# Whole pre-norm transformer layer in raw Bass: on-chip setup, stacked bf16-split causal attention, routed low-rank FFN and hand-counted semaphores across five engines

A Trainium2 kernel in raw Bass, reviewed for correctness before it was run.

## The reference

~~~python
import numpy as np
import jax
import jax.numpy as jnp
def _softmax(x, axis=-1):
    return jax.nn.softmax(x, axis=axis)
def _gelu(x):
    return jax.nn.gelu(x, approximate=True)
def _silu(x):
    return jax.nn.silu(x)
def _sigmoid(x):
    return jax.nn.sigmoid(x)
def _layernorm(x, axis=-1, eps=1e-05):
    m = jnp.mean(x, axis=axis, keepdims=True)
    v = jnp.var(x, axis=axis, keepdims=True)
    return (x - m) / jnp.sqrt(v + eps)
def _scatter_add(tgt, idx, src, axis=0):
    return tgt.at[idx].add(src)
def _segment_sum(src, seg, n):
    return jax.ops.segment_sum(src, seg, n)
kernel_name = 'mk_seq_preln_d1_jaxref_r8_2d3d94'
def setup_inputs(seed: int=0):
    np.random.seed(seed)
    _w = jnp.asarray
    def _L0_attn_setup():
        import jax, jax.numpy as jnp
        import numpy as np
        N_HEADS = 16
        ROPE_BASE = 10000.0
        def _rope_tables(seq_len, d_head, dtype):
            inv_freq = 1.0 / ROPE_BASE ** (jnp.arange(0, d_head, 2, dtype=jnp.float32) / d_head)
            t = jnp.arange(seq_len, dtype=jnp.float32)
            freqs = t[:, None] * inv_freq[None, :]
            return (jnp.cos(freqs).astype(dtype), jnp.sin(freqs).astype(dtype))
        def _apply_rope(x, cos, sin):
            half = x.shape[-1] // 2
            x1, x2 = (x[..., :half], x[..., half:])
            return jnp.concatenate([x1 * cos - x2 * sin, x2 * cos + x1 * sin], axis=-1)
        key = jax.random.key(seed)
        k1, k2, k3 = jax.random.split(key, 3)
        d_model = 128
        x = jax.random.normal(k1, (2, 256, d_model), dtype=jnp.float32)
        w_qkv = jax.random.normal(k2, (d_model, 3 * d_model), dtype=jnp.float32) * d_model ** (-0.5)
        w_out = jax.random.normal(k3, (d_model, d_model), dtype=jnp.float32) * d_model ** (-0.5)
        return {'x': x, 'w_qkv': w_qkv, 'w_out': w_out}
    _L0_attn_in = _L0_attn_setup()
    def _L0_ffn_setup():
        import jax, jax.numpy as jnp
        import numpy as np
        B, S, D = (8, 512, 128)
        E, R, K = (6, 16, 2)
        key = jax.random.key(seed)
        ks = jax.random.split(key, 9)
        sc = 0.02
        return {'x': jax.random.normal(ks[0], (B, S, D), jnp.float32), 'base_W': jax.random.normal(ks[1], (D, D), jnp.float32) * sc, 'base_b': jax.random.normal(ks[2], (D,), jnp.float32) * sc, 'shared_A': jax.random.normal(ks[3], (R, D), jnp.float32) * sc, 'shared_B': jax.random.normal(ks[4], (D, R), jnp.float32) * sc, 'routed_A': jax.random.normal(ks[5], (E, R, D), jnp.float32) * sc, 'routed_B': jax.random.normal(ks[6], (E, D, R), jnp.float32) * sc, 'router_W': jax.random.normal(ks[7], (E, D), jnp.float32) * sc, 'router_b': jax.random.normal(ks[8], (E,), jnp.float32) * sc}
    _L0_ffn_in = _L0_ffn_setup()
    _d = {'L0_attn_x': _L0_attn_in['x'], 'L0_attn_w_qkv': _L0_attn_in['w_qkv'], 'L0_attn_w_out': _L0_attn_in['w_out'], 'L0_ffn_base_W': _L0_ffn_in['base_W'], 'L0_ffn_base_b': _L0_ffn_in['base_b'], 'L0_ffn_shared_A': _L0_ffn_in['shared_A'], 'L0_ffn_shared_B': _L0_ffn_in['shared_B'], 'L0_ffn_routed_A': _L0_ffn_in['routed_A'], 'L0_ffn_routed_B': _L0_ffn_in['routed_B'], 'L0_ffn_router_W': _L0_ffn_in['router_W'], 'L0_ffn_router_b': _L0_ffn_in['router_b']}
    _x0 = _d['L0_attn_x']
    _d['L0_attn_x'] = jax.random.normal(jax.random.fold_in(jax.random.key(seed), 1), (1, 2048, 128), dtype=_x0.dtype)
    del _x0
    return _d
def reference(L0_attn_x, L0_attn_w_qkv, L0_attn_w_out, L0_ffn_base_W, L0_ffn_base_b, L0_ffn_shared_A, L0_ffn_shared_B, L0_ffn_routed_A, L0_ffn_routed_B, L0_ffn_router_W, L0_ffn_router_b):
    def _L0_attn_ref(x, w_qkv, w_out):
        import jax, jax.numpy as jnp
        import numpy as np
        N_HEADS = 16
        ROPE_BASE = 10000.0
        def _rope_tables(seq_len, d_head, dtype):
            inv_freq = 1.0 / ROPE_BASE ** (jnp.arange(0, d_head, 2, dtype=jnp.float32) / d_head)
            t = jnp.arange(seq_len, dtype=jnp.float32)
            freqs = t[:, None] * inv_freq[None, :]
            return (jnp.cos(freqs).astype(dtype), jnp.sin(freqs).astype(dtype))
        def _apply_rope(x, cos, sin):
            half = x.shape[-1] // 2
            x1, x2 = (x[..., :half], x[..., half:])
            return jnp.concatenate([x1 * cos - x2 * sin, x2 * cos + x1 * sin], axis=-1)
        B, S, D = x.shape
        H = N_HEADS
        dh = D // H
        scale = dh ** (-0.5)
        qkv = x @ w_qkv
        q, k, v = jnp.split(qkv, 3, axis=-1)
        def to_heads(t):
            return t.reshape(B, S, H, dh).transpose(0, 2, 1, 3)
        q, k, v = (to_heads(q), to_heads(k), to_heads(v))
        cos, sin = _rope_tables(S, dh, x.dtype)
        q = _apply_rope(q, cos, sin)
        k = _apply_rope(k, cos, sin)
        scores = jnp.einsum('bhqd,bhkd->bhqk', q, k) * scale
        causal = jnp.tril(jnp.ones((S, S), dtype=bool))
        scores = jnp.where(causal, scores, jnp.finfo(scores.dtype).min)
        attn = jax.nn.softmax(scores, axis=-1)
        out = jnp.einsum('bhqk,bhkd->bhqd', attn, v)
        out = out.transpose(0, 2, 1, 3).reshape(B, S, D)
        return out @ w_out
    def _L0_ffn_ref(x, base_W, base_b, shared_A, shared_B, routed_A, routed_B, router_W, router_b):
        import jax, jax.numpy as jnp
        import numpy as np
        B, S, D = (8, 512, 128)
        E, R, K = (6, 16, 2)
        base_out = jax.lax.stop_gradient(jnp.einsum('bsi,oi->bso', x, base_W) + base_b)
        shared_out = jnp.einsum('bsr,or->bso', jnp.einsum('bsi,ri->bsr', x, shared_A), shared_B)
        logits = jnp.einsum('bsi,ei->bse', x, router_W) + router_b
        gate = jax.nn.softmax(logits, axis=-1)
        topk_w, topk_i = jax.lax.top_k(gate, K)
        sparse_w = jnp.sum(jax.nn.one_hot(topk_i, E, dtype=gate.dtype) * topk_w[..., None], axis=-2)
        sparse_w = sparse_w / (jnp.sum(sparse_w, axis=-1, keepdims=True) + 1e-06)
        h = jnp.einsum('bsi,eri->bser', x, routed_A)
        routed_outs = jnp.einsum('bser,eor->bseo', h, routed_B)
        routed_out = jnp.einsum('bseo,bse->bso', routed_outs, sparse_w)
        return base_out + shared_out + routed_out
    x = L0_attn_x
    x = x + _L0_attn_ref(_layernorm(x, axis=-1), L0_attn_w_qkv, L0_attn_w_out)
    x = x + _L0_ffn_ref(_layernorm(x, axis=-1), L0_ffn_base_W, L0_ffn_base_b, L0_ffn_shared_A, L0_ffn_shared_B, L0_ffn_routed_A, L0_ffn_routed_B, L0_ffn_router_W, L0_ffn_router_b)
    return x
_drawn_inputs = setup_inputs
def setup_inputs(seed=0):
    import zlib
    import numpy as np
    out = dict(_drawn_inputs(seed))
    spreads = {}
    factors = {'L0_ffn_base_b': 2.956,
     'L0_ffn_shared_A': 3.329,
     'L0_ffn_shared_B': 3.351,
     'L0_ffn_routed_A': 4.586,
     'L0_ffn_routed_B': 4.614,
     'L0_ffn_router_W': 5.675,
     'L0_ffn_router_b': 8.0}
    for name, (base, spread) in spreads.items():
        noise = np.random.default_rng([zlib.crc32(name.encode()), seed]).standard_normal(out[name].shape)
        drawn = base * np.exp(spread * noise) if base else spread * noise
        out[name] = jnp.asarray(drawn.astype(out[name].dtype))
    for name, factor in factors.items():
        out[name] = (out[name] * factor).astype(out[name].dtype)
    return out
~~~

## The kernel

A first version; none has passed the check yet.

The kernel runs layernorm, 16-head causal attention with RoPE and a top-2 routed low-rank FFN for 2048 tokens in four 512-token chunks, all resident in SBUF. Queries and keys are split into three bf16 parts and stacked along partitions, so that one 64-row matmul per head recovers near-fp32 scores. Spare stacked rows hold ones for keys and zeros for queries, and they carry a row-maximum shift only when a bound on the scores demands it. Setup fills go to ScalarE while it is idle, and projections and FFN jobs are slotted between score units to keep TensorE busy.

~~~python
from contextlib import ExitStack
import concourse.bass as bass
import numpy as np
from concourse import mybir
F32 = mybir.dt.float32
BF16 = mybir.dt.bfloat16
I32 = mybir.dt.int32
ALU = mybir.AluOpType
ACT = mybir.ActivationFunctionType
AX = mybir.AxisListType
P = 128
S = 2048
D = 128
H = 16
DH = D // H
NP = H // 2
HALF = NP * DH // 2
CH = 512
NC = S // CH
TC = CH // P
NT = S // P
GH = 4
NG = H // GH
E, R = 6, 16
RD = R + E * R
SCALE = DH ** -0.5
EPS = 1e-5
BOUND = 60.0
MASKED = -3.0e38
ONE_ONE = float(np.array([0x3F803F80], np.uint32).view(np.float32)[0])
SLOTS = ((0, 0), (0, 1), (1, 0), (1, 1), (0, 2), (2, 0))
SHIFT = len(SLOTS)
SHIFT_ROWS = 3
SPAN = DH
SIDE = P // 2
K_ORDER = sorted((part, slot) for slot, (part, _) in enumerate(SLOTS))
Q_ORDER = sorted((part, slot) for slot, (_, part) in enumerate(SLOTS))
BY_POOL_K = (2,)
BY_POOL_Q = (2, 4)
NS = 3
NPB = 7
LAG = 5
def plan():
    units, blocks = [], []
    for c in range(NC):
        for g in range(NG):
            work = [("full", kt) for kt in range(4 * c + 1)] + [("ends", 4 * c + 1), ("mid", 4 * c + 2)]
            for n, (kind, kt) in enumerate(work):
                diagonal = kt >= 4 * c
                mine = []
                for pair in ((0, 1),) if kind == "mid" else ((0,), (1,)):
                    mine.append(len(units))
                    units.append(dict(c=c, g=g, kind=kind, kt=kt, pairs=pair, diagonal=diagonal, block=len(blocks)))
                blocks.append(dict(c=c, g=g, kind=kind, kt=kt, units=mine, first=n == 0,
                                   last=n == len(work) - 1, diagonal=diagonal))
    return units, blocks
UNITS, BLOCKS = plan()
MASKS_THROUGH = [sum(u["diagonal"] for u in UNITS[:n + 1]) for n in range(len(UNITS))]
FIRST_UNIT = [next(n for n, u in enumerate(UNITS) if u["c"] == c) for c in range(NC)]
def blocks_by_unit():
    due = {}
    for b, block in enumerate(BLOCKS):
        at = block["units"][-1] + LAG
        due.setdefault(min(at, FIRST_UNIT[1]) if block["c"] == 0 else at, []).append(b)
    return due
def pieces(unit_kind):
    return {"full": [(0, 0, CH, 0)],
            "ends": [(0, P, CH - P, 0), (2, CH - P, P, CH - P)],
            "mid": [(0, 2 * P, 2 * P, 0)]}[unit_kind]
SWAPPED_PRODUCTS = 2
FIRST_PROJECT = ("L", "T", "K", "KS", "KP", "Q", "QS", "QP", "B", "V")
PROJECT = ("L", "T", "K", "KS", "KP", "Q", "QS", "V", "QP", "B")
FINISH = ("N0", "N1", "N2", "N3", "A", "O", "M", "X", "R", "W", "U", "F")
NO_PRODUCT = ("L", "KP", "QP", "M", "W")
MAKES_INPUT = ("L", "QP", "M", "W")
EARLY_FINISH = FINISH[0:NG - 1]
WARM = {"N3": 3, "A": 4, "O": 3, "X": 22, "R": 3, "U": 19, "F": 3}
WARM_START = 18
WARM_PARTS = 7
PLACES = (
    (0, 4, 5, 6, 7, 8, 9, 9, 9, 15),
    (7, 7, 8, 12, 13, 18, 19, 25, 28, 29, 31, 33, 35, 36, 36, 42, 44, 50, 50, 51),
    (4, 10, 11, 12, 16, 20, 20, 26, 30, 31, 33, 35, 37, 40, 40, 47, 51, 56, 61, 68),
    (5, 7, 13, 19, 31, 34, 34, 48, 63, 65, 85, 92, 94, 102, 104),
)
def projections(c):
    return [(name, c) for name in (PROJECT if c else FIRST_PROJECT)
            if c < SWAPPED_PRODUCTS or name not in ("KS", "QS")]
def schedule():
    jobs = projections(0)
    first, at = len(jobs), {}
    for c, places in enumerate(PLACES):
        mine = (projections(c + 1) if c + 1 < NC else []) + [(name, c - 1) for name in FINISH if c]
        if c == NC - 1:
            mine += [(name, c) for name in EARLY_FINISH]
        assert len(mine) == len(places)
        for job, place in zip(mine, places):
            at.setdefault(FIRST_UNIT[c] + place, []).append(len(jobs))
            jobs.append(job)
    tail = list(range(len(jobs), len(jobs) + len(FINISH) - len(EARLY_FINISH)))
    jobs += [(name, NC - 1) for name in FINISH[len(EARLY_FINISH):]]
    return jobs, first, at, tail
JOBS, FIRST_JOBS, JOBS_AT, TAIL_JOBS = schedule()
IS_PRODUCT = [name not in NO_PRODUCT for name, _ in JOBS]
FEEDS = {max(m for m in range(n) if IS_PRODUCT[m] or JOBS[m][0] in MAKES_INPUT)
         for n in range(len(JOBS)) if IS_PRODUCT[n]}
PRODUCTS = [sum(IS_PRODUCT[:n + 1]) for n in range(len(JOBS))]
def build(nc, x, w_qkv, rope_c, rope_s, w_out, w_down, w_up, w_base, router_b, ident, head_sum,
          lower, future, out):
    x_t = x.rearrange("(n p) d -> p n d", p=P)
    out_t = out.rearrange("(n p) d -> p n d", p=P)
    with ExitStack() as ctx:
        def sb(name, shape, dt=F32):
            return ctx.enter_context(nc.sbuf_tensor(name, shape, dt))
        def sem(name):
            return ctx.enter_context(nc.semaphore(name))
        wqkv = sb("wqkv", [P, 5, D])
        wout = sb("wout", [P, D])
        wdown = sb("wdown", [P, RD + E])
        wup = sb("wup", [RD + 1, D])
        wbase = sb("wbase", [P, D])
        rbias = sb("rbias", [P, E])
        idf = sb("idf", [P, P])
        idb = sb("idb", [P, P], BF16)
        hsum = sb("hsum", [P, H])
        low = sb("low", [P, E, E])
        fut = sb("fut", [P, P])
        futb = sb("futb", [P, P], BF16)
        cosT = sb("cosT", [P, 2, CH])
        sinT = sb("sinT", [P, 2, CH])
        xs = sb("xs", [P, NT, D])
        kst = sb("kst", [P, NP, S], BF16)
        ones_pair = sb("ones_pair", [P, 1])
        qst = sb("qst", [P, NP, S], BF16)
        va = sb("va", [P, NT, H, DH + 1])
        pbuf = sb("pbuf", [P, NPB, 2 * CH])
        oT = sb("oT", [P, 2, NG, CH])
        xn = sb("xn", [P, TC, D])
        xnT = sb("xnT", [P, CH])
        rot = sb("rot", [P, 2, CH])
        rest = sb("rest", [P, 2, CH])
        parts = sb("parts", [P, 2, 3, CH], BF16)
        stats = sb("stats", [P, TC, 6])
        mv = sb("mv", [P, 2, TC, 2])
        var = sb("var", [P, 2, TC])
        rstd = sb("rstd", [P, 2, TC])
        sq = sb("sq", [P, 2, TC])
        absmax = sb("absmax", [P, 2])
        kmax = sb("kmax", [P, 1])
        bnd = sb("bnd", [P, 1])
        bmax = sb("bmax", [1, 1])
        flag = sb("flag", [1, NC], I32)
        rec = sb("rec", [P, TC, GH])
        att = sb("att", [P, TC, D])
        low_rank = sb("low_rank", [P, TC, P])
        lg = sb("lg", [P, TC, E])
        small = sb("small", [P, TC])
        chosen = sb("chosen", [P, TC])
        gate = sb("gate", [P, TC, E])
        above = sb("above", [P, TC, E, E])
        ties = sb("ties", [P, TC, E, E])
        rank = sb("rank", [P, TC, E])
        rmax = sb("rmax", [P, TC, H])
        mparts = sb("mparts", [P, TC, 2, SHIFT_ROWS, NP])
        mrest = sb("mrest", [P, TC, H])
        mbf = sb("mbf", [P, TC, H], BF16)
        mrow = sb("mrow", [2 * SHIFT_ROWS * NP, CH], BF16)
        ps = ctx.enter_context(nc.psum_tensor("ps", [P, NS, 2, CH], F32))
        po = ctx.enter_context(nc.psum_tensor("po", [P, CH], F32))
        pm = ctx.enter_context(nc.psum_tensor("pm", [P, CH], F32))
        def bank(n):
            name, c = JOBS[n]
            if c == 0 and name in ("K", "KS", "Q", "QS"):
                at = ("K", "KS", "Q", "QS").index(name)
                return ps[:, at // 2, at % 2, :]
            if n == TAIL_JOBS[-1]:
                return ps[:, 1, 0, :]
            return pm[:, :]
        def fed(n):
            if JOBS[n][1] == 0 and JOBS[n][0] in ("K", "KS", "Q", "QS"):
                return 2
            return PRODUCTS[n]
        x_in = [sem(f"x_in{c}") for c in range(NC)]
        rope_in = [sem(f"rope_in{c}") for c in range(NC)]
        ident_in, qkv_in, const_in, ffn_in = sem("ident_in"), sem("qkv_in"), sem("const_in"), sem("ffn_in")
        zeroed = sem("zeroed")
        filled = sem("filled")
        ones_set = sem("ones_set")
        warm_ready = sem("warm_ready")
        vec = sem("vec")
        parts_ready = sem("parts_ready")
        keys_in = [sem(f"keys_in{c}") for c in range(NC)]
        queries_in = [sem(f"queries_in{c}") for c in range(NC)]
        moments_ready = sem("moments_ready")
        rstd_ready = sem("rstd_ready")
        pool_steps = sem("pool_steps")
        keys_by_pool = sem("keys_by_pool")
        queries_by_pool = sem("queries_by_pool")
        v_ready = sem("v_ready")
        flag_ready = sem("flag_ready")
        job_fed = sem("job_fed")
        job_full = sem("job_full")
        scores_ready = sem("scores_ready")
        exp_ready = sem("exp_ready")
        masked = sem("masked")
        block_done = sem("block_done")
        o_free = sem("o_free")
        logits_ready = sem("logits_ready")
        logits_exp = sem("logits_exp")
        y_ready = sem("y_ready")
        stored = sem("stored")
        max_masks = [sem(f"max_masks{c}") for c in range(NC)]
        max_scores = [sem(f"max_scores{c}") for c in range(NC)]
        max_taken = [sem(f"max_taken{c}") for c in range(NC)]
        max_vec = [sem(f"max_vec{c}") for c in range(NC)]
        max_rows = [sem(f"max_rows{c}") for c in range(NC)]
        max_stacked = [sem(f"max_stacked{c}") for c in range(NC)]
        block = ctx.enter_context(nc.Block())
        def at_flag(engine, c):
            engine.wait_ge(flag_ready, c + 1)
            return engine.value_load(flag[0:1, c:c + 1], min_val=0, max_val=1)
        def norm_at(c):
            return 1 if c == 1 else 0
        def inverse_sqrt(engine, then, c):
            at = norm_at(c)
            v, r, s = var[:, at, :], rstd[:, at, :], sq[:, at, :]
            then(engine.tensor_scalar(v, mv[:, at, :, 1], EPS, None, ALU.add))
            then(engine.tensor_scalar(r.bitcast(I32), v.bitcast(I32), -0.5, float(0x5F3759DF), ALU.mult, ALU.add))
            for _ in range(3):
                then(engine.tensor_tensor(s, r, r, ALU.mult))
                if engine is nc.gpsimd:
                    then(engine.tensor_tensor(s, s, v, ALU.mult))
                    then(engine.tensor_scalar(s, s, -0.5, 1.5, ALU.mult, ALU.add))
                    then(engine.tensor_tensor(r, r, s, ALU.mult))
                else:
                    then(engine.scalar_tensor_tensor(s, s, -0.5, v, ALU.mult, ALU.mult))
                    then(engine.scalar_tensor_tensor(r, s, 1.5, r, ALU.add, ALU.mult))
        def side(stacked, e):
            return stacked[e * SIDE:(e + 1) * SIDE]
        def key_slot(r, c):
            return kst[r:P:SPAN, :, c * CH:(c + 1) * CH]
        def query_slot(r, c):
            return qst[r:P:SPAN, :, c * CH:(c + 1) * CH]
        def wait_for_keys(engine, c):
            if c == 0:
                engine.wait_ge(keys_in[0], 16 * (len(SLOTS) - len(BY_POOL_K)))
                engine.wait_ge(keys_by_pool, 16 * len(BY_POOL_K))
            else:
                engine.wait_ge(keys_in[c], 16 * len(SLOTS))
        def wait_for_queries(engine, c):
            if c == 0:
                engine.wait_ge(queries_in[0], 16 * (len(SLOTS) - len(BY_POOL_Q)))
                engine.wait_ge(queries_by_pool, 16 * len(BY_POOL_Q))
            else:
                engine.wait_ge(queries_in[c], 16 * len(SLOTS))
        @block.sync
        def _(sp):
            def load_chunk(c):
                cols = slice(c * CH, (c + 1) * CH)
                sp.dma_start(xs[:, c * TC:(c + 1) * TC, :], x_t[:, c * TC:(c + 1) * TC, :]).then_inc(x_in[c], 16)
                if c == 0:
                    sp.dma_start(idf[:, :], ident).then_inc(ident_in, 16)
                    sp.dma_start(wqkv[:, :, :], w_qkv).then_inc(qkv_in, 16)
                sp.dma_start(cosT[:, c % 2, :], rope_c[:, cols]).then_inc(rope_in[c], 16)
                sp.dma_start(sinT[:, c % 2, :], rope_s[:, cols]).then_inc(rope_in[c], 16)
            def stack(c):
                sp.wait_ge(filled, 2 * c + 2)
                for n, (part, r) in enumerate(K_ORDER):
                    if c or n not in BY_POOL_K:
                        sp.wait_ge(parts_ready, 6 * c + part + 1)
                        sp.dma_start(key_slot(r, c), parts[:, 0, part, :]).then_inc(keys_in[c], 16)
                for n, (part, r) in enumerate(Q_ORDER):
                    if c or n not in BY_POOL_Q:
                        sp.wait_ge(parts_ready, 6 * c + 3 + part + 1)
                        sp.dma_start(query_slot(r, c), parts[:, 1, part, :]).then_inc(queries_in[c], 16)
            def stack_maxima(c):
                with sp.If(at_flag(sp, c) > 0):
                    sp.wait_ge(max_rows[c], 1)
                    for e in range(2):
                        sp.dma_start(qst[e * SIDE + SHIFT:e * SIDE + SHIFT + SPAN * SHIFT_ROWS:SPAN, :, c * CH:(c + 1) * CH],
                                     mrow[e * SHIFT_ROWS * NP:(e + 1) * SHIFT_ROWS * NP, :]).then_inc(max_stacked[c], 16)
                    sp.wait_ge(max_stacked[c], 32)
            def store(c):
                sp.wait_ge(y_ready, c + 1)
                sp.dma_start(out_t[:, c * TC:(c + 1) * TC, :], xs[:, c * TC:(c + 1) * TC, :]).then_inc(stored, 16)
            load_chunk(0)
            load_chunk(1)
            for dst, src in ((hsum, head_sum), (fut, future)):
                sp.dma_start(dst[:, :], src).then_inc(const_in, 16)
            sp.dma_start(low[:, :, :], lower).then_inc(const_in, 16)
            stack(0)
            for dst, src in ((wout, w_out), (wdown, w_down), (wup, w_up), (wbase, w_base), (rbias, router_b)):
                sp.dma_start(dst[:, :], src).then_inc(ffn_in, 16)
            stack_maxima(0)
            for c in range(1, NC):
                stack(c)
                if 2 <= c + 1 < NC:
                    load_chunk(c + 1)
                if c >= 2:
                    store(c - 2)
                stack_maxima(c)
            store(NC - 2)
            store(NC - 1)
            sp.wait_ge(stored, 16 * NC)
        @block.gpsimd
        def _(pool):
            nc.gpsimd.memset(va[:, :, :, DH:DH + 1], 1.0).then_inc(zeroed, 1)
            steps = [0]
            def then(ins):
                steps[0] += 1
                ins.then_inc(pool_steps, 1)
                pool.wait_ge(pool_steps, steps[0])
            pool.wait_ge(moments_ready, 1)
            inverse_sqrt(nc.gpsimd, then, 1)
            nc.gpsimd.engine_nop().then_inc(rstd_ready, 1)
            pool.wait_ge(filled, 2)
            for n in BY_POOL_K:
                part, r = K_ORDER[n]
                pool.wait_ge(parts_ready, part + 1)
                nc.gpsimd.dma_start(key_slot(r, 0), parts[:, 0, part, :]).then_inc(keys_by_pool, 16)
            for n in BY_POOL_Q:
                part, r = Q_ORDER[n]
                pool.wait_ge(parts_ready, 3 + part + 1)
                nc.gpsimd.dma_start(query_slot(r, 0), parts[:, 1, part, :]).then_inc(queries_by_pool, 16)
            for u, unit in enumerate(UNITS):
                if not unit["diagonal"]:
                    continue
                pool.wait_ge(exp_ready, u + 1)
                buf = pbuf[:, u % NPB, :]
                if unit["kind"] == "mid":
                    edges = [buf.rearrange("p (h q) -> p h q", h=4)[:, :, 0:P]]
                else:
                    heads = buf.rearrange("p (h q) -> p h q", h=2)
                    edges = [heads[:, :, place:place + P] for _, _, _, place in pieces(unit["kind"])]
                for edge in edges:
                    ins = nc.gpsimd.affine_select(out=edge, in_=edge, compare_op=ALU.is_ge, fill=0.0, base=0,
                                                  pattern=[[0, edge.shape[1]], [1, P]], channel_multiplier=-1)
                ins.then_inc(masked, 1)
        @block.scalar
        def _(act):
            def fill(c):
                cols = slice(c * CH, (c + 1) * CH)
                shape = [P, NP, CH // 2]
                nc.scalar.copy(kst[:, :, cols].bitcast(F32), ones_pair[:, 0:1].unsqueeze(2).broadcast_to(shape)).then_inc(filled, 1)
                nc.scalar.copy(qst[:, :, cols].bitcast(F32), xnT[:, 0:1].unsqueeze(2).broadcast_to(shape)).then_inc(filled, 1)
            act.wait_ge(warm_ready, 1)
            act.wait_ge(ones_set, 1)
            for c in range(NC):
                fill(c)
            for u, unit in enumerate(UNITS):
                act.wait_ge(scores_ready, u + 1)
                if u >= NPB:
                    act.wait_ge(block_done, UNITS[u - NPB]["block"] + 1)
                nc.scalar.activation(pbuf[:, u % NPB, :], ps[:, u % NS, :, :].rearrange("p b q -> p (b q)"),
                                     ACT.Exp, scale=SCALE).then_inc(exp_ready, 1)
                for n in JOBS_AT.get(u, ()):
                    if JOBS[n][0] == "R":
                        act.wait_ge(logits_ready, JOBS[n][1] + 1)
                        nc.scalar.activation(gate[:, :, :], lg[:, :, :], ACT.Exp).then_inc(logits_exp, 1)
            act.wait_ge(logits_ready, NC)
            nc.scalar.activation(gate[:, :, :], lg[:, :, :], ACT.Exp).then_inc(logits_exp, 1)
        @block.vector
        def _(dve):
            steps = [0]
            def then(ins):
                steps[0] += 1
                ins.then_inc(vec, 1)
                dve.wait_ge(vec, steps[0])
            def moments(c, again=False):
                for t in range(TC):
                    ins = nc.vector.bn_stats(stats[:, t, :], xs[:, c * TC + t, :])
                then(ins)
                for t in range(TC):
                    ins = nc.vector.bn_aggr(mv[:, norm_at(c), t, :], stats[:, t, :])
                if c == 1 and not again:
                    ins.then_inc(moments_ready, 1)
                else:
                    then(ins)
            def layernorm(c, again=False):
                at = norm_at(c)
                if c == 1 and not again:
                    dve.wait_ge(rstd_ready, 1)
                else:
                    inverse_sqrt(nc.vector, then, c)
                for t in range(TC):
                    ins = nc.vector.tensor_scalar(xn[:, t, :], xs[:, c * TC + t, :], mv[:, at, t, 0:1], rstd[:, at, t:t + 1],
                                                  ALU.subtract, ALU.mult)
                then(ins)
            def evacuate(block_index):
                b = BLOCKS[block_index]
                dve.wait_ge(block_done, block_index + 1)
                nc.vector.tensor_copy(oT[:, b["c"] % 2, b["g"], :], po[:, :]).then_inc(o_free, 1)
            def rotate(which, c, product, swapped):
                if not swapped:
                    dve.wait_ge(rope_in[c], 32)
                    then(nc.vector.tensor_tensor(rot[:, which, :], product, cosT[:, c % 2, :], ALU.mult))
                if swapped:
                    then(nc.vector.tensor_tensor(rest[:, which, :], product, sinT[:, c % 2, :], ALU.mult))
                elif c >= SWAPPED_PRODUCTS:
                    for here in range(0, P, HALF):
                        there = here ^ HALF
                        ins = nc.vector.tensor_tensor(rest[there:there + HALF, which, :], product[here:here + HALF, :],
                                                      sinT[here:here + HALF, c % 2, :], ALU.mult)
                    then(ins)
            def split(which, c):
                then(nc.vector.tensor_tensor(rot[:, which, :], rot[:, which, :], rest[:, which, :], ALU.add))
                if c:
                    wait_for_keys(dve, c - 1)
                    wait_for_queries(dve, c - 1)
                whole, left, part = rot[:, which, :], rest[:, which, :], parts[:, which, :, :]
                done = 6 * c + 3 * which
                nc.vector.tensor_copy(part[:, 0, :], whole).then_inc(parts_ready, 1)
                dve.wait_ge(parts_ready, done + 1)
                then(nc.vector.tensor_tensor(left, whole, part[:, 0, :], ALU.subtract))
                nc.vector.tensor_copy(part[:, 1, :], left).then_inc(parts_ready, 1)
                dve.wait_ge(parts_ready, done + 2)
                nc.vector.tensor_tensor(part[:, 2, :], left, part[:, 1, :], ALU.subtract).then_inc(parts_ready, 1)
            def bound(c):
                then(nc.vector.tensor_reduce(absmax[:, :], rot[:, :, :], AX.X, ALU.max, apply_absolute_value=True))
                if c:
                    then(nc.vector.tensor_tensor(kmax[:, :], kmax[:, :], absmax[:, 0:1], ALU.max))
                else:
                    then(nc.vector.tensor_copy(kmax[:, :], absmax[:, 0:1]))
                then(nc.vector.tensor_tensor(bnd[:, :], absmax[:, 1:2], kmax[:, :], ALU.mult))
            def choose():
                shape = [P, TC, E, E]
                this, other = (gate[:, :, :].unsqueeze(3).broadcast_to(shape), gate[:, :, :].unsqueeze(2).broadcast_to(shape))
                per_token = small[:, :].unsqueeze(2).broadcast_to([P, TC, E])
                then(nc.vector.tensor_tensor(ties[:, :, :, :], other, this, ALU.is_equal))
                nc.vector.tensor_reduce(small[:, :], gate[:, :, :], AX.X, ALU.add)
                then(nc.vector.tensor_tensor(ties[:, :, :, :], ties[:, :, :, :],
                                             low[:, :, :].unsqueeze(1).broadcast_to(shape), ALU.mult))
                then(nc.vector.tensor_tensor(above[:, :, :, :], other, this, ALU.is_gt))
                then(nc.vector.tensor_tensor(above[:, :, :, :], above[:, :, :, :], ties[:, :, :, :], ALU.add))
                then(nc.vector.tensor_reduce(rank[:, :, :], above[:, :, :, :], AX.X, ALU.add))
                then(nc.vector.scalar_tensor_tensor(gate[:, :, :], rank[:, :, :], 1.5, gate[:, :, :], ALU.is_lt, ALU.mult))
                then(nc.vector.tensor_reduce(chosen[:, :], gate[:, :, :], AX.X, ALU.add))
                then(nc.vector.scalar_tensor_tensor(small[:, :], small[:, :], 1e-6, chosen[:, :], ALU.mult, ALU.add))
                then(nc.vector.reciprocal(small[:, :], small[:, :]))
                then(nc.vector.tensor_tensor(gate[:, :, :], gate[:, :, :], per_token, ALU.mult))
            def take(n):
                name, c = JOBS[n]
                if name not in NO_PRODUCT:
                    dve.wait_ge(job_full, PRODUCTS[n])
                tiles = slice(c * TC, (c + 1) * TC)
                product = bank(n)
                by_tile = product.rearrange("p (t d) -> p t d", t=TC)
                if name == "L":
                    if c != 1:
                        dve.wait_ge(x_in[c], 16)
                        moments(c)
                    layernorm(c)
                elif name in ("T", "A", "X"):
                    then(nc.vector.tensor_copy(xnT[:, :], product))
                elif name in ("K", "KS", "Q", "QS"):
                    which = 0 if name[0] == "K" else 1
                    rotate(which, c, product, len(name) == 2)
                elif name == "KP":
                    split(0, c)
                elif name == "QP":
                    split(1, c)
                    bound(c)
                elif name == "V":
                    nc.vector.tensor_copy(va[:, tiles, :, 0:DH],
                                          product.rearrange("p (t h d) -> p t h d", t=TC, h=H)).then_inc(v_ready, 1)
                    dve.wait_ge(v_ready, c + 1)
                elif name == "B":
                    then(nc.vector.tensor_reduce(bmax[:, :], product[0:1, 0:H], AX.X, ALU.max))
                    nc.vector.tensor_scalar(flag[0:1, c:c + 1], bmax[:, :], BOUND / SCALE, None,
                                            ALU.is_gt).then_inc(flag_ready, 1)
                elif name[0] == "N":
                    g = int(name[1])
                    heads = product.rearrange("p (t j r) -> p t j r", t=TC, j=GH)
                    then(nc.vector.reciprocal(rec[:, :, :], heads[:, :, :, DH]))
                    then(nc.vector.tensor_tensor(
                        att[:, :, g * GH * DH:(g + 1) * GH * DH].rearrange("p t (j d) -> p t j d", j=GH),
                        heads[:, :, :, 0:DH], rec[:, :, :].unsqueeze(3).broadcast_to([P, TC, GH, DH]), ALU.mult))
                elif name == "O":
                    then(nc.vector.tensor_tensor(xs[:, tiles, :], by_tile, xs[:, tiles, :], ALU.add))
                elif name == "M":
                    moments(c, again=True)
                    layernorm(c, again=True)
                elif name == "R":
                    dve.wait_ge(ffn_in, 16 * 5)
                    then(nc.vector.tensor_tensor(lg[:, :, :], by_tile[:, :, RD:RD + E],
                                                 rbias[:, :].unsqueeze(1).broadcast_to([P, TC, E]), ALU.add))
                    then(nc.vector.tensor_reduce(small[:, :], lg[:, :, :], AX.X, ALU.max))
                    nc.vector.tensor_tensor(lg[:, :, :], lg[:, :, :], small[:, :].unsqueeze(2).broadcast_to([P, TC, E]),
                                            ALU.subtract).then_inc(logits_ready, 1)
                    then(nc.vector.tensor_copy(low_rank[:, :, 0:RD], by_tile[:, :, 0:RD]))
                elif name == "W":
                    dve.wait_ge(logits_exp, c + 1)
                    choose()
                    routed = low_rank[:, :, R:RD].rearrange("p t (e r) -> p t e r", e=E)
                    then(nc.vector.tensor_tensor(routed, routed,
                                                 gate[:, :, :].unsqueeze(3).broadcast_to([P, TC, E, R]), ALU.mult))
                elif name == "U":
                    then(nc.vector.tensor_copy(att[0:RD + 1, :, :].rearrange("p t d -> p (t d)"), product[0:RD + 1, :]))
                elif name == "F":
                    nc.vector.tensor_tensor(xs[:, tiles, :], by_tile, xs[:, tiles, :], ALU.add).then_inc(y_ready, 1)
                    dve.wait_ge(y_ready, c + 1)
                if n in FEEDS:
                    nc.vector.engine_nop().then_inc(job_fed, 1)
            def row_maxima(c):
                with dve.If(at_flag(dve, c) > 0):
                    dve.wait_ge(ident_in, 16)
                    dve.wait_ge(const_in, 16 * 3)
                    nc.vector.tensor_copy(idb[:, :], idf[:, :]).then_inc(max_masks[c], 1)
                    nc.vector.tensor_copy(futb[:, :], fut[:, :]).then_inc(max_masks[c], 1)
                    for t in range(TC):
                        width = (c * TC + t + 1) * P
                        with dve.Fori(0, NP) as pair:
                            for e in range(2):
                                dve.wait_ge(max_scores[c], t * H + pair * 2 + (e + 1))
                                nc.vector.tensor_reduce(
                                    rmax[:, t, bass.ds(pair * 2 + e, 1)],
                                    ps[:, :, :, :].rearrange("p a b q -> p (a b q)")[:, 0:width],
                                    AX.X, ALU.max).then_inc(max_taken[c], 1)
                    dve.wait_ge(max_taken[c], TC * H)
                    n = [0]
                    def after(ins):
                        n[0] += 1
                        ins.then_inc(max_vec[c], 1)
                        dve.wait_ge(max_vec[c], n[0])
                    after(nc.vector.tensor_scalar(mrest[:, :, :], rmax[:, :, :], -1.0, None, ALU.mult))
                    by_half = mbf[:, :, :].rearrange("p t (n e) -> p t e n", e=2)
                    for part in range(SHIFT_ROWS):
                        after(nc.vector.tensor_copy(mbf[:, :, :], mrest[:, :, :]))
                        for t in range(TC):
                            after(nc.vector.tensor_copy(mparts[:, t, :, part, :], by_half[:, t, :, :]))
                        if part + 1 < SHIFT_ROWS:
                            after(nc.vector.tensor_tensor(mrest[:, :, :], mrest[:, :, :], mbf[:, :, :], ALU.subtract))
                    dve.wait_ge(max_scores[c], TC * H + 1)
                    nc.vector.tensor_copy(mrow[:, :], ps[0:2 * SHIFT_ROWS * NP, 0, 0, :]).then_inc(max_rows[c], 1)
                    dve.wait_ge(max_rows[c], 1)
                nc.vector.engine_nop()
            nc.vector.memset(xnT[:, :], 0.0).then_inc(warm_ready, 1)
            nc.vector.memset(ones_pair[:, :], ONE_ONE).then_inc(ones_set, 1)
            nc.vector.memset(po[:, :], 0.0).then_inc(ones_set, 1)
            nc.vector.memset(low_rank[:, :, RD:P], 1.0).then_inc(ones_set, 1)
            for n in range(FIRST_JOBS):
                take(n)
                if JOBS[n][0] == "T":
                    dve.wait_ge(x_in[1], 16)
                    moments(1)
            row_maxima(0)
            due = blocks_by_unit()
            for u in range(len(UNITS)):
                if u in FIRST_UNIT[1:]:
                    row_maxima(FIRST_UNIT.index(u))
                for b in due.get(u, ()):
                    if BLOCKS[b]["last"]:
                        evacuate(b)
                for n in JOBS_AT.get(u, ()):
                    take(n)
            evacuate(len(BLOCKS) - 1)
            for n in TAIL_JOBS:
                take(n)
        @block.tensor
        def _(pe):
            def scores(u):
                unit = UNITS[u]
                c, g, kt = unit["c"], unit["g"], unit["kt"]
                if u >= NS:
                    pe.wait_ge(exp_ready, u - NS + 1)
                for at, pair in enumerate(unit["pairs"]):
                    for dk, q0, n, place in pieces(unit["kind"]):
                        key = (kt + dk) * P
                        q = c * CH + q0
                        for e in range(2):
                            ins = nc.tensor.matmul(ps[:, u % NS, e, at * 2 * P + place:at * 2 * P + place + n],
                                                   side(kst, e)[:, g * 2 + pair, key:key + P],
                                                   side(qst, e)[:, g * 2 + pair, q:q + n], start=True, stop=True)
                ins.then_inc(scores_ready, 1)
            def values(b):
                blk = BLOCKS[b]
                last_unit = blk["units"][-1]
                if blk["diagonal"]:
                    pe.wait_ge(masked, MASKS_THROUGH[last_unit])
                else:
                    pe.wait_ge(exp_ready, last_unit + 1)
                if blk["first"]:
                    pe.wait_ge(v_ready, blk["c"] + 1)
                    group = blk["c"] * NG + blk["g"]
                    if group:
                        pe.wait_ge(o_free, group)
                what = pieces(blk["kind"])
                for i, (dk, q0, n, place) in enumerate(what):
                    for j in range(GH):
                        head = blk["g"] * GH + j
                        if blk["kind"] == "mid":
                            buf, at = last_unit, (j % 2) * CH + (j // 2) * 2 * P
                        else:
                            buf, at = blk["units"][j // 2], (j % 2) * CH + place
                        ins = nc.tensor.matmul(po[32 * j:32 * j + DH + 1, q0:q0 + n], va[:, blk["kt"] + dk, head, :],
                                               pbuf[:, buf % NPB, at:at + n], start=blk["first"],
                                               stop=blk["last"] and i + 1 == len(what), skip_group_check=True)
                ins.then_inc(block_done, 1)
            def base(product):
                for t in range(TC):
                    nc.tensor.matmul(product[:, t * P:(t + 1) * P], xnT[:, t * P:(t + 1) * P], wbase[:, :],
                                     start=t == 0, stop=False, skip_group_check=True)
            def job(n):
                name, c = JOBS[n]
                if name in NO_PRODUCT:
                    return
                pe.wait_ge(job_fed, fed(n))
                product = bank(n)
                tile = lambda t: slice(t * P, (t + 1) * P)
                if name in ("T", "A", "X"):
                    src = {"T": xn, "A": att, "X": xn}[name]
                    for t in range(TC):
                        ins = nc.tensor.transpose(product[:, tile(t)], src[:, t, :], idf[:, :])
                elif name in ("K", "KS", "Q", "QS"):
                    which = ("K", "KS", "Q", "QS").index(name)
                    ins = nc.tensor.matmul(product, wqkv[:, which, :], xnT[:, :], start=True, stop=True)
                elif name == "V":
                    for t in range(TC):
                        ins = nc.tensor.matmul(product[:, tile(t)], xnT[:, tile(t)], wqkv[:, 4, :], start=True, stop=True)
                elif name == "B":
                    pe.wait_ge(const_in, 16 * 3)
                    ins = nc.tensor.matmul(product[0:1, 0:H], bnd[:, :], hsum[:, :], start=True, stop=True)
                elif name[0] == "N":
                    g = int(name[1])
                    pe.wait_ge(o_free, c * NG + g + 1)
                    for t in range(TC):
                        ins = nc.tensor.transpose(product[:, tile(t)], oT[:, c % 2, g, tile(t)], idf[:, :])
                elif name == "O":
                    pe.wait_ge(ffn_in, 16 * 5)
                    for t in range(TC):
                        ins = nc.tensor.matmul(product[:, tile(t)], xnT[:, tile(t)], wout[:, :], start=True, stop=True)
                elif name == "R":
                    for t in range(TC):
                        ins = nc.tensor.matmul(product[:, t * P:t * P + RD + E], xnT[:, tile(t)], wdown[:, :],
                                               start=True, stop=True)
                    if n in TAIL_JOBS:
                        ins.then_inc(job_full, 1)
                        base(bank(TAIL_JOBS[-1]))
                        return
                elif name == "U":
                    for t in range(TC):
                        ins = nc.tensor.transpose(product[0:RD + 1, tile(t)], low_rank[:, t, 0:RD + 1], idf[:, :])
                elif name == "F":
                    if n not in TAIL_JOBS:
                        base(product)
                    for t in range(TC):
                        ins = nc.tensor.matmul(product[:, tile(t)], att[0:RD + 1, t, :], wup[:, :], start=False, stop=True,
                                               skip_group_check=True)
                ins.then_inc(job_full, 1)
            def row_maxima(c):
                with pe.If(at_flag(pe, c) > 0):
                    pe.wait_ge(max_masks[c], 2)
                    pe.wait_ge(filled, 2 * c + 2)
                    wait_for_keys(pe, c)
                    wait_for_queries(pe, c)
                    if c:
                        pe.wait_ge(exp_ready, FIRST_UNIT[c])
                    for t in range(TC):
                        tile = c * TC + t
                        keys = (tile + 1) * P
                        for pair in range(NP):
                            for e in range(2):
                                if t + pair + e:
                                    pe.wait_ge(max_taken[c], t * H + pair * 2 + e)
                                for k0 in range(0, keys, CH):
                                    n = min(CH, keys - k0)
                                    bank = k0 // CH
                                    edge = k0 + n == keys
                                    ins = nc.tensor.matmul(ps[:, bank // 2, bank % 2, 0:n],
                                                           side(qst, e)[:, pair, tile * P:(tile + 1) * P],
                                                           side(kst, e)[:, pair, k0:k0 + n],
                                                           start=True, stop=not edge, skip_group_check=True)
                                ins = nc.tensor.matmul(ps[:, bank // 2, bank % 2, n - P:n], idb[:, :], futb[:, :],
                                                       start=False, stop=True, skip_group_check=True)
                                ins.then_inc(max_scores[c], 1)
                    pe.wait_ge(max_taken[c], TC * H)
                    pe.wait_ge(max_vec[c], 1 + SHIFT_ROWS * (1 + TC) + SHIFT_ROWS - 1)
                    rows = 2 * SHIFT_ROWS * NP
                    for t in range(TC):
                        ins = nc.tensor.transpose(ps[0:rows, 0, 0, t * P:(t + 1) * P],
                                                  mparts[:, t, :, :, :].rearrange("p a b n -> p (a b n)"), idf[:, :])
                    ins.then_inc(max_scores[c], 1)
                    pe.wait_ge(max_stacked[c], 32)
                pe.nop()
            def keep_warm(times, left, right):
                for _ in range(times):
                    nc.tensor.matmul(ps[:, NS - 1, 1, :], left, right, start=True, stop=True)
            pe.wait_ge(warm_ready, 1)
            zeros = xnT[:, :].bitcast(BF16)
            keep_warm(WARM_START, zeros[:, 0:P], zeros[:, 0:CH])
            pe.wait_ge(ident_in, 16)
            pe.wait_ge(qkv_in, 16)
            for n in range(FIRST_JOBS):
                if JOBS[n][0] == "B":
                    keep_warm(WARM_PARTS, wqkv[:, 0, :], xnT[:, :])
                job(n)
            pe.wait_ge(ones_set, 3)
            pe.wait_ge(zeroed, 2)
            due = blocks_by_unit()
            for u in range(len(UNITS)):
                if u in FIRST_UNIT:
                    c = FIRST_UNIT.index(u)
                    row_maxima(c)
                    pe.wait_ge(filled, 2 * c + 2)
                    wait_for_keys(pe, c)
                    wait_for_queries(pe, c)
                scores(u)
                for b in due.get(u, ()):
                    values(b)
                for n in JOBS_AT.get(u, ()):
                    job(n)
            for u in range(len(UNITS), len(UNITS) + LAG):
                for b in due.get(u, ()):
                    values(b)
            for n in TAIL_JOBS:
                keep_warm(WARM.get(JOBS[n][0], 0), kst[:, 0, 0:P], kst[:, 0, 0:CH])
                job(n)
def rope_tables(order):
    inv = (np.float32(1.0) / np.float32(10000.0) ** (np.arange(0, DH, 2, dtype=np.float32) / np.float32(DH))).astype(np.float32)
    angle = (np.arange(S, dtype=np.float32)[:, None] * inv[None, :]).astype(np.float32)
    half = DH // 2
    d = order % DH
    cos, sin = np.cos(angle), np.sin(angle)
    sign = np.where(d < half, -1.0, 1.0).astype(np.float32)
    return np.ascontiguousarray(cos[:, d % half].T), np.ascontiguousarray((sin[:, d % half] * sign).T)
def kernel(L0_attn_x, L0_attn_w_qkv, L0_attn_w_out, L0_ffn_base_W, L0_ffn_base_b, L0_ffn_shared_A,
           L0_ffn_shared_B, L0_ffn_routed_A, L0_ffn_routed_B, L0_ffn_router_W, L0_ffn_router_b):
    from concourse import bacc
    from concourse.bass_utils import run_bass_kernel_spmd
    e, d, n = np.meshgrid(np.arange(2), np.arange(DH), np.arange(NP), indexing="ij")
    order = ((2 * n + e) * DH + d).reshape(-1)
    swapped = ((2 * n + e) * DH + (d + DH // 2) % DH).reshape(-1)
    w = np.asarray(L0_attn_w_qkv)
    w_q, w_k, w_v = w[:, :D], w[:, D:2 * D], w[:, 2 * D:]
    cos, sin = rope_tables(order)
    first = SWAPPED_PRODUCTS * CH
    sin[:, first:] = sin[np.arange(P) ^ HALF, first:]
    arrays = {
        "x": np.asarray(L0_attn_x).reshape(S, D),
        "w_qkv": np.stack([w_k[:, order], w_k[:, swapped], w_q[:, order], w_q[:, swapped], w_v], axis=1),
        "rope_c": cos,
        "rope_s": sin,
        "w_out": np.asarray(L0_attn_w_out),
        "w_down": np.concatenate([np.asarray(L0_ffn_shared_A), np.asarray(L0_ffn_routed_A).reshape(E * R, D),
                                  np.asarray(L0_ffn_router_W)]).T,
        "w_up": np.concatenate([np.asarray(L0_ffn_shared_B).T,
                                np.asarray(L0_ffn_routed_B).transpose(0, 2, 1).reshape(E * R, D),
                                np.asarray(L0_ffn_base_b)[None, :]]),
        "w_base": np.asarray(L0_ffn_base_W).T,
        "router_b": np.broadcast_to(np.asarray(L0_ffn_router_b)[None, :], (P, E)),
        "ident": np.eye(P, dtype=np.float32),
        "head_sum": (order[:, None] // DH == np.arange(H)[None, :]).astype(np.float32),
        "lower": np.broadcast_to(np.tril(np.ones((E, E), np.float32), -1)[None], (P, E, E)),
        "future": np.triu(np.full((P, P), MASKED, np.float32), 1),
    }
    arrays = {name: np.ascontiguousarray(a) for name, a in arrays.items()}
    nc = bacc.Bacc("TRN2", target_bir_lowering=False, num_devices=1)
    args = {name: nc.dram_tensor(f"{name}_dram", a.shape, F32, kind="ExternalInput").ap() for name, a in arrays.items()}
    out = nc.dram_tensor("out_dram", (S, D), F32, kind="ExternalOutput").ap()
    build(nc, **args, out=out)
    result = run_bass_kernel_spmd(nc, [{f"{name}_dram": a for name, a in arrays.items()}], core_ids=[0])
    return result.results[0]["out_dram"].reshape(1, S, D)
~~~

## The check

The check is the build for the chip, then a run in the instruction-level simulator with its race detector on. The run must end, and the outputs must be finite and agree with the reference within bounds. The ways it can end:

A. it passes
B. a data race: two accesses to the same memory (SBUF, PSUM or DRAM) that nothing orders, a PSUM bank conflict among them
C. a semaphore race: a wait that different increments can meet, or an increment or clear that is not ordered with a wait and can change what the wait sees
D. deadlock or hang: instructions wait on each other for ever, whether the build finds the cycle, the simulator stops, or the run times out
E. NaN or inf turns up in an output or on the way
F. wrong values: finite, but they differ from the reference by more than the check allows
G. a read of memory that was never written or still holds another tile's data, or an access out of bounds
H. the build refuses the kernel: no space, an operand or instruction that the hardware rules do not allow, or a check of the builder such as low-precision accumulation
I. the chip stops the program with an error

## The review, before the run

**`xnT` as the zero source of the query fill (least trust).**
- VectorE clears it with `nc.vector.memset(xnT[:, :], 0.0).then_inc(warm_ready, 1)`.
- ScalarE waits for `warm_ready` and `ones_set`, then runs `fill(c)` for all four chunks. Each one reads `xnT[:, 0:1]` in the copy into `qst`.
- VectorE overwrites the same column in job T of chunk 0: `then(nc.vector.tensor_copy(xnT[:, :], product))`.
- That write waits only for `job_full` ≥ 1. TensorE's T waits for `job_fed`, `ident_in` and `qkv_in`.
- ScalarE's only signal here is `filled`. It is waited on by SP in `stack`, by Pool before its stacking DMAs, and by TensorE before scores. VectorE never waits on it, and no wait of TensorE before T carries it. The read and the write are therefore unordered.

The timing is bad too. A fill copy has 8 × 256 = 2048 fp32 elements per partition, about 1.9 µs at one element per 1.2 GHz cycle plus the fixed cost of an instruction. Eight copies last about 15 µs. T needs one load, a layernorm and four transposes, well under that. Later chunks' spare query rows would receive normalised activations, with the low fp32 half reinterpreted as bf16.

**`zeroed`.**
- The only increment is `nc.gpsimd.memset(va[:, :, :, DH:DH + 1], 1.0).then_inc(zeroed, 1)`, so the total is 1.
- TensorE asks for `pe.wait_ge(zeroed, 2)` after the first jobs, so it can never pass. ScalarE then stops at `scores_ready` 1, VectorE at the next `job_full`, and SP at the next chunk's `parts_ready`.
- This is a certain hang, but it comes after job V. The unordered T write comes earlier in the same run.

**Checked and found safe.**
- `ones_set`: three VectorE memsets. ScalarE's wait for 1 needs `ones_pair`, which is set first; TensorE waits for 3.
- First-job feed counts: `FEEDS` in the first ten jobs is {0,1,2,3,5,7,8}. B needs 6 and gets 6; V needs 7 and gets 7. K, KS, Q and QS use four separate `ps` banks and need 2.
- TensorE's `WARM_START` warm-up reads of `xnT` precede its T job in program order, so VectorE's `job_full` wait covers that reader. Only ScalarE is missed.
- `mv`, `var` and `rstd` for chunk 1 use slot 1 and pass to Pool and back through `moments_ready` and `rstd_ready`.
- `stack` waits for `filled` at 2c+2 before the DMAs land over the filled rows. `keys_in` and `queries_in` count 16 per DMA and are waited at full totals, with Pool's share on its own semaphores.
- `parts` reuse: `split` waits for the previous chunk's stacking DMAs.
- `pbuf` has 7 slots. Values are issued by five units after a block's last unit, and exp waits on `block_done` of unit u−7, with no cycle.
- Job table: units start at 0, 20, 72 and 156 of 272. `PLACES` lengths 10, 20, 20 and 15 match the job lists.
- Space: roughly 165 KiB per partition of SBUF, below the usable amount the Trainium skill's SBUF page gives. PSUM uses 6 + 1 + 1 = 8 banks.
- `po` is cleared before use. Heads start at partitions 0, 32, 64 and 96, so each has its own quadrant.
- The score bound for these inputs is near 80, against 60/SCALE ≈ 170, so the row-maximum branch should be skipped.

**Doubtful but likely fine.** The stacking DMAs have differently shaped sides, [16, 8, 512] against [128, 512], but equal element order. Runtime `If` and `Fori` are built even when not taken. The inverse square root uses an integer bit guess plus three Newton steps, which is accurate enough.

**Which comes first.** Both faults are reachable on every run. A race detector that checks each access meets the `xnT` conflict during setup. The simulator can report the hang only after every engine has stalled.

Chances: A 1%, B 60%, C 2%, D 32%, E 1%, F 1%, G 1%, H 2%, I 0%.

Forecast: B

## The result

The version failed with a data race.

~~~text
RaceCondition: Single-core race (core 0)
WRITE(xnT) without proper synchronization with prior op READ(xnT) which is Activation instruction #8, but this WRITE is only synchronized with Activation instructions through #0.
Prior Instruction I-492 : ACT TensorCopy out=[dt.float32@qst_set+768:[[8192, 128], [1024, 8], [1, 256]]] in=[dt.float32@xnT_set:[[512, 128], [0, 8], [0, 256]]]  update:S[filled]++1
Current Instruction I-1356 : DVE TensorCopy wait:S[job_full]>=1 out=[dt.float32@xnT_set:[[512, 128], [1, 512]]] in=[dt.float32@pm_set:[[512, 128], [1, 512]]]  update:S[vec]++1
~~~

## The repair

A later version passed the same check. Against the failing version:

~~~diff
--- before.py
+++ after.py
@@ -130,7 +130,7 @@
         sinT = sb("sinT", [P, 2, CH])
         xs = sb("xs", [P, NT, D])
         kst = sb("kst", [P, NP, S], BF16)
-        ones_pair = sb("ones_pair", [P, 1])
+        fillers = sb("fillers", [P, 2])
         qst = sb("qst", [P, NP, S], BF16)
         va = sb("va", [P, NT, H, DH + 1])
         pbuf = sb("pbuf", [P, NPB, 2 * CH])
@@ -341,10 +341,9 @@
             def fill(c):
                 cols = slice(c * CH, (c + 1) * CH)
                 shape = [P, NP, CH // 2]
-                nc.scalar.copy(kst[:, :, cols].bitcast(F32), ones_pair[:, 0:1].unsqueeze(2).broadcast_to(shape)).then_inc(filled, 1)
-                nc.scalar.copy(qst[:, :, cols].bitcast(F32), xnT[:, 0:1].unsqueeze(2).broadcast_to(shape)).then_inc(filled, 1)
-            act.wait_ge(warm_ready, 1)
-            act.wait_ge(ones_set, 1)
+                nc.scalar.copy(kst[:, :, cols].bitcast(F32), fillers[:, 0:1].unsqueeze(2).broadcast_to(shape)).then_inc(filled, 1)
+                nc.scalar.copy(qst[:, :, cols].bitcast(F32), fillers[:, 1:2].unsqueeze(2).broadcast_to(shape)).then_inc(filled, 1)
+            act.wait_ge(ones_set, 2)
             for c in range(NC):
                 fill(c)
             for u, unit in enumerate(UNITS):
@@ -535,7 +534,8 @@
                     dve.wait_ge(max_rows[c], 1)
                 nc.vector.engine_nop()
             nc.vector.memset(xnT[:, :], 0.0).then_inc(warm_ready, 1)
-            nc.vector.memset(ones_pair[:, :], ONE_ONE).then_inc(ones_set, 1)
+            nc.vector.memset(fillers[:, 0:1], ONE_ONE).then_inc(ones_set, 1)
+            nc.vector.memset(fillers[:, 1:2], 0.0).then_inc(ones_set, 1)
             nc.vector.memset(po[:, :], 0.0).then_inc(ones_set, 1)
             nc.vector.memset(low_rank[:, :, RD:P], 1.0).then_inc(ones_set, 1)
             for n in range(FIRST_JOBS):
@@ -694,8 +694,8 @@
                 if JOBS[n][0] == "B":
                     keep_warm(WARM_PARTS, wqkv[:, 0, :], xnT[:, :])
                 job(n)
-            pe.wait_ge(ones_set, 3)
-            pe.wait_ge(zeroed, 2)
+            pe.wait_ge(ones_set, 4)
+            pe.wait_ge(zeroed, 1)
             due = blocks_by_unit()
             for u in range(len(UNITS)):
                 if u in FIRST_UNIT:
~~~

## Which parts matter

Each of these was run through the same check:

- only the part of the repair at lines 697 to 698 (from `pe.wait_ge(ones_set, 3)`) of the failing version: failed with a data race, as before
- the repair without its part at lines 697 to 698 (from `pe.wait_ge(ones_set, 3)`) of the failing version: deadlocked ("DeadlockException: Deadlock detected! / simulate(): machine quiescent with 26 timeline(s) still parked — deadlock: /   core 0 I-107: parked on SemWait { wait: SyncWait { sync_type: semaphore, id: 117, ant_name: Some("parts_ready"), wait_mode: sem_ge_imm, wait_value: Some(7), wait_reg: None }, receive_overhead_ns: 0 }")

## Why

**Two lines and no order between them.** VectorE clears `xnT` with `nc.vector.memset(xnT[:, :], 0.0).then_inc(warm_ready, 1)`. ScalarE borrows that buffer as a source of zeros: `nc.scalar.copy(qst[:, :, cols].bitcast(F32), xnT[:, 0:1]...)`, once for each of four chunks. VectorE later reuses the buffer for its real purpose in job T of chunk 0, `then(nc.vector.tensor_copy(xnT[:, :], product))`.

The read after the memset is ordered by `act.wait_ge(warm_ready, 1)`. Nothing orders the reuse after the reads. ScalarE's fills increment only `filled`, and VectorE never waits on `filled`. The T write waits on `job_full` ≥ 1. That comes from TensorE, whose path to its T job passes `warm_ready`, `ident_in`, `qkv_in` and `job_fed`, none of which ScalarE raises.

**How the message follows.** Each `fill(c)` is two copies, so the query copy of `fill(3)` is the eighth ScalarE copy, the tool's "Activation instruction #8". Its output offset `qst_set+768` is 3 × 256 fp32 elements, which is chunk 3. The input step `[0, 256]` is the broadcast of one column. The writer carries `wait:S[job_full]>=1`, reads `pm_set` and covers all 512 columns: job T of chunk 0. "through #0" says that VectorE has seen no ScalarE progress at all.

Later writes to `xnT` are ordered. T of chunk 1 is issued at unit 4, after `scores(4)`. With `NS = 3` those scores wait for `exp_ready` ≥ 2, and ScalarE reaches its exponentials only after all eight fills.

**What in the repair cures it.** `fillers` holds the packed ones in column 0 and zeros in column 1. Each column is written once and never again, so the fills no longer read a buffer that is reused. `act.wait_ge(ones_set, 2)` covers exactly the first two memsets. ScalarE then has no need of `warm_ready`. This removes the conflicting pair; it does not hide it from the checker.

**What cures something else.** The hunk at lines 697 to 698 has no part in the race: applied alone, the version still fails with the race. The rest without it deadlocks, so the version held a second fault behind the first.

- `zeroed` has one increment, on the Pool memset of `va`, and TensorE asks for 2.
- In code order that wait stands after the first ten jobs and before `row_maxima(0)` and every score.
- VectorE goes on to job T of chunk 1 and waits there for a `job_full` that TensorE would raise only after the stuck wait.
- SP, in `stack(1)`, waits for 6 × 1 + 0 + 1 = 7 on `parts_ready`, the value in the message. Job KP of chunk 1 would raise it, and VectorE never gets there.
- TensorE is the holder; the printed SP wait is downstream.

Raising `ones_set` to 4 matches the extra memset, so that the wait still covers `low_rank`. That variant and the `zeroed` change were not run apart. By count, `ones_set` ≥ 3 can pass with four increments, so `zeroed` alone explains the deadlock.

**Not settled.** The runs do not show whether the fill and the T write overlapped in simulated time. A VectorE wait for `filled` ≥ 8 before T would also order the pair, possibly at the price of a stall (not run).

## On a chip

It could do harm: the architecture overview of the Trainium skill says that engines run independently and meet only through semaphores, so T's copy may land while fills are still reading. By the code, an affected query fill would store fp32 activations as pairs of bf16; the even columns would get raw low mantissa bits, whose exponent can be anything, and the exponentials could then overflow or give NaN. No chip run is shown, and whether the copy really arrives that early depends on timing that the evidence does not fix.

## The review in hindsight

The review named the racing pair and the letter. What decided it was asking who waits on `filled`: "VectorE never waits on it, and no wait of TensorE before T carries it." It also counted `zeroed` at 1 against 2 and placed that hang after the race. The failing run reported the race and not the hang, and the repair without its last hunk deadlocked with SP parked at `parts_ready`, which bears this out.

One step is weaker than it reads: "T needs one load, a layernorm and four transposes, well under that." This leaves out the `WARM_START = 18` warm-up matmuls and the wait on `qkv_in`, both of which stand before T in TensorE's code, and it gives no total for T's side. The tool lists the last fill's read as the prior operation, so nothing shown confirms that the write came before the fills ended. The missing order was enough for the forecast; the claim that "Later chunks' spare query rows would receive normalised activations" should have been put as possible.

## What to carry to other kernels

When one buffer serves briefly as a constant source and later as a working tile, list every reader of the constant and find the wait that makes the next writer see those readers finish; a wait on the producer's semaphore covers only the first direction. A reader's completion semaphore orders only the engines that wait on it, directly or through a chain. When setup work moves to another engine, recount each setup semaphore's increments against its waits. A first error can hide a second, as the deadlock here showed once the race was gone.
